# A change to a kernel

A Trainium2 kernel in raw Bass. Each change is traced through the code before it is run; then its result is given, and at the end why.

## The reference

~~~python
import numpy as np
import jax
import jax.numpy as jnp
def _softmax(x, axis=-1):
    return jax.nn.softmax(x, axis=axis)
def _gelu(x):
    return jax.nn.gelu(x, approximate=True)
def _silu(x):
    return jax.nn.silu(x)
def _sigmoid(x):
    return jax.nn.sigmoid(x)
def _layernorm(x, axis=-1, eps=1e-05):
    m = jnp.mean(x, axis=axis, keepdims=True)
    v = jnp.var(x, axis=axis, keepdims=True)
    return (x - m) / jnp.sqrt(v + eps)
def _scatter_add(tgt, idx, src, axis=0):
    return tgt.at[idx].add(src)
def _segment_sum(src, seg, n):
    return jax.ops.segment_sum(src, seg, n)
kernel_name = 'mk_rec_standalone_d1_rec_r8_f1486a'
def setup_inputs(seed: int=0):
    np.random.seed(seed)
    _w = jnp.asarray
    def _rec_inputs():
        import jax
        import jax.numpy as jnp
        _rk = jax.random.key(seed)
        r_feature = -0.0002422 + 0.999987 * jax.random.normal(jax.random.fold_in(_rk, 1), (2048, 200, 64), jnp.float32)
        return r_feature
    r_feature = _rec_inputs()
    def _L0_rec_setup():
        import jax, jax.numpy as jnp
        import numpy as np
        B, F, E = (256, 200, 64)
        key = jax.random.key(seed)
        k1, k2 = jax.random.split(key)
        feature = jax.random.normal(k1, (B, F, E), dtype=jnp.float32)
        weight = 0.01 * jax.random.normal(k2, (F, E, E), dtype=jnp.float32)
        return {'feature': feature, 'weight': weight}
    _L0_rec_all = _L0_rec_setup()
    _L0_rec_in = {k: v for k, v in _L0_rec_all.items() if k in ('weight',)}
    del _L0_rec_all
    return {'r_feature': r_feature, 'L0_rec_weight': _L0_rec_in['weight']}
def reference(r_feature, L0_rec_weight):
    import jax
    import jax.numpy as jnp
    def _L0_rec_ref(feature, weight):
        import jax, jax.numpy as jnp
        import numpy as np
        B, F, E = (256, 200, 64)
        bilinear = jnp.einsum('bie,ied->bid', feature, weight)
        out = jnp.einsum('bid,bjd->bij', bilinear, feature)
        return out
    y = _L0_rec_ref(r_feature, L0_rec_weight)
    return y
_drawn_inputs = setup_inputs
def setup_inputs(seed=0):
    import zlib
    import numpy as np
    out = dict(_drawn_inputs(seed))
    spreads = {}
    factors = {}
    for name, (base, spread) in spreads.items():
        noise = np.random.default_rng([zlib.crc32(name.encode()), seed]).standard_normal(out[name].shape)
        drawn = base * np.exp(spread * noise) if base else spread * noise
        out[name] = jnp.asarray(drawn.astype(out[name].dtype))
    for name, factor in factors.items():
        out[name] = (out[name] * factor).astype(out[name].dtype)
    return out
~~~

## The kernel

This version passes the check below.

~~~python
from contextlib import ExitStack
import concourse.bass as bass
from concourse import mybir
from concourse.alu_op_type import AluOpType as ALU
F32 = mybir.dt.float32
def feature_interaction(nc, feature, weight, out):
    B, F, E = feature.shape
    NB = 128
    BLOCKS = B // NB
    FH = F // 2
    GROUP = 8
    GROUPS = [GROUP] * (FH // GROUP) + [FH % GROUP]
    NG = len(GROUPS)
    XSLOTS = 5
    PB = 2
    SETS_B = NB // PB
    TILES = 3
    OSLOTS = 6
    XTSLOTS = 2
    FA = FH // 16 * 16
    AHEAD = 2
    assert 2 * E == 128 and B % NB == 0 and FH % GROUP and NG % 2 == 1
    assert PB * F <= 512 and OSLOTS % 2 == 0 and SETS_B % TILES == 1
    feature_v = feature.rearrange("b f e -> b (f e)")
    weight_v = weight.rearrange("(m h) e d -> h e m d", h=2)
    out_v = out.rearrange("b (m h) j -> m b (h j)", h=2)
    ctx = ExitStack()
    with ctx:
        def sbuf(name, shape):
            return ctx.enter_context(nc.sbuf_tensor(name, shape, F32))
        def sem(name):
            return ctx.enter_context(nc.semaphore(name))
        w = sbuf("w", [128, FH, E])
        ident = sbuf("ident", [128, 128])
        x = sbuf("x", [128, XSLOTS, 2 * GROUP * E])
        xt = sbuf("xt", [128, XTSLOTS, GROUP * NB])
        ft = sbuf("ft", [128, NB, F + 1])
        bl = sbuf("bl", [128, NB, FH])
        staging = sbuf("staging", [FH, OSLOTS, PB, 2, F])
        ps = [ctx.enter_context(nc.psum_tensor(f"ps{q}", [128, 2, 512], F32)) for q in range(4)]
        transpose_tile = [ps[3][:].rearrange("p a c -> p (a c)"), ps[2][:].rearrange("p a c -> p (a c)")]
        bilinear_tile = [ps[0][:].rearrange("p a c -> p (a c)"), ps[1][:].rearrange("p a c -> p (a c)")]
        w_loaded = [sem(f"w_loaded{g}") for g in range(NG)]
        x_loaded = [sem(f"x_loaded{i}") for i in range(XSLOTS)]
        ident_zero = sem("ident_zero")
        ident_ready = sem("ident_ready")
        transposed = sem("transposed")
        spread = sem("spread")
        swapped = sem("swapped")
        bilinear_done = sem("bilinear_done")
        bl_stored = sem("bl_stored")
        scores_done = sem("scores_done")
        staged_act = sem("staged_act")
        staged_dve = sem("staged_dve")
        out_written = [sem(f"out_written{i}") for i in range(OSLOTS)]
        rest_written = [sem(f"rest_written{i}") for i in range(OSLOTS // 2)]
        block = ctx.enter_context(nc.Block())
        def wait_staged(engine, n, s):
            if s % 2 == 0:
                engine.wait_ge(staged_act, n * (SETS_B // 2) + s // 2 + 1)
            else:
                engine.wait_ge(staged_dve, n * (SETS_B // 2) + s // 2 + 1)
        @block.sync
        def _(sp):
            def load_x(n, g):
                at = n * NG + g
                if at >= XSLOTS:
                    sp.wait_ge(transposed, at - XSLOTS + 1)
                size = 2 * E * GROUPS[g]
                sp.dma_start(x[:, at % XSLOTS, 0:size],
                             feature_v[n * NB:(n + 1) * NB, 2 * E * GROUP * g:2 * E * GROUP * g + size]
                             ).then_inc(x_loaded[at % XSLOTS], 16)
            def load_w(g):
                ms = slice(GROUP * g, GROUP * g + GROUPS[g])
                for h in range(2):
                    sp.dma_start(w[64 * h:64 * h + 64, ms, :], weight_v[h, :, ms, :]).then_inc(w_loaded[g], 16)
            def store(n, s):
                slot = (n * SETS_B + s) % OSLOTS
                wait_staged(sp, n, s)
                sp.dma_start(out_v[0:FA, n * NB + PB * s:n * NB + PB * (s + 1), :], staging[0:FA, slot]
                             ).then_inc(out_written[slot], 16)
                if s % 2:
                    wait_staged(sp, n, s - 1)
                    sp.dma_start(out_v[FA:FH, n * NB + PB * (s - 1):n * NB + PB * (s + 1), :],
                                 staging[FA:FH, slot - 1:slot + 1].rearrange("p s b h j -> p (s b) (h j)")
                                 ).then_inc(rest_written[slot // 2], 16)
            for g in range(XSLOTS):
                load_x(0, g)
                load_w(g)
            for n in range(BLOCKS):
                for g in range(NG):
                    if n == 0 and g + XSLOTS < NG:
                        load_w(g + XSLOTS)
                    if n * NG + g + XSLOTS < BLOCKS * NG:
                        load_x((n * NG + g + XSLOTS) // NG, (g + XSLOTS) % NG)
                for s in range(SETS_B):
                    store(n, s)
            for slot in range(OSLOTS):
                uses = (BLOCKS * SETS_B - slot + OSLOTS - 1) // OSLOTS
                sp.wait_ge(out_written[slot], 16 * uses)
                if slot % 2:
                    sp.wait_ge(rest_written[slot // 2], 16 * uses)
        @block.gpsimd
        def _(pool):
            nc.gpsimd.memset(ident[:], 0.0).then_inc(ident_zero, 1)
            pool.wait_ge(ident_zero, 1)
            nc.gpsimd.affine_select(out=ident[:], in_=ident[:], compare_op=ALU.not_equal, fill=1.0,
                                    base=0, pattern=[[-1, 128]], channel_multiplier=1
                                    ).then_inc(ident_ready, 1)
        @block.tensor
        def _(pe):
            def transposes(n, g):
                at = n * NG + g
                pe.wait_ge(x_loaded[at % XSLOTS], 16 * (at // XSLOTS + 1))
                if g >= 2:
                    pe.wait_ge(spread, n * NG + g - 1)
                elif g == 1 and n:
                    wait_staged(pe, n - 1, SETS_B - 2)
                for c in range(GROUPS[g]):
                    last = nc.tensor.transpose(transpose_tile[g % 2][:, NB * c:NB * (c + 1)],
                                               x[:, at % XSLOTS, 2 * E * c:2 * E * (c + 1)], ident[:])
                last.then_inc(transposed, 1)
            def bilinear(n, g):
                pe.wait_ge(spread, n * NG + g + 1)
                if n == 0:
                    pe.wait_ge(w_loaded[g], 32)
                if g >= 2:
                    pe.wait_ge(bl_stored, n * NG + g - 1)
                elif n:
                    wait_staged(pe, n - 1, SETS_B - 1 if g == 0 else SETS_B - 3)
                for c in range(GROUPS[g]):
                    m = GROUP * g + c
                    for h in range(2):
                        last = nc.tensor.matmul(bilinear_tile[g % 2][64 * h:64 * h + 64, NB * c:NB * (c + 1)],
                                                w[64 * h:64 * h + 64, m, :],
                                                xt[64 * h:64 * h + 64, (n * NG + g) % XTSLOTS, NB * c:NB * (c + 1)],
                                                start=True, stop=True)
                last.then_inc(bilinear_done, 1)
            def scores(n, s):
                if s == 0:
                    pe.wait_ge(swapped, (n + 1) * NG)
                    pe.wait_ge(bl_stored, (n + 1) * NG)
                if s >= TILES:
                    wait_staged(pe, n, s - TILES)
                for b in range(PB):
                    for h in range(2):
                        last = nc.tensor.matmul(ps[s % TILES][0:FH, h, F * b:F * (b + 1)],
                                                bl[64 * h:64 * h + 64, PB * s + b, :],
                                                ft[64 * h:64 * h + 64, PB * s + b, 1 - h:1 - h + F],
                                                start=True, stop=True)
                last.then_inc(scores_done, 1)
            pe.wait_ge(ident_ready, 1)
            for g in range(AHEAD):
                transposes(0, g)
            for n in range(BLOCKS):
                for g in range(NG):
                    bilinear(n, g)
                    if g + AHEAD < NG:
                        transposes(n, g + AHEAD)
                for s in range(SETS_B):
                    scores(n, s)
                if n + 1 < BLOCKS:
                    for g in range(AHEAD):
                        transposes(n + 1, g)
        def stage(engine, copy, staged, n, s):
            slot = (n * SETS_B + s) % OSLOTS
            engine.wait_ge(scores_done, n * SETS_B + s + 1)
            used = (n * SETS_B + s) // OSLOTS
            if used:
                engine.wait_ge(out_written[slot], 16 * used)
                engine.wait_ge(rest_written[slot // 2], 16 * used)
            copy(staging[:, slot, :, :, :].rearrange("p b h j -> p h b j"),
                 ps[s % TILES][0:FH, :, 0:PB * F].rearrange("p h (b j) -> p h b j", j=F)
                 ).then_inc(staged, 1)
        @block.scalar
        def _(act):
            def spread_out(n, g):
                at = n * NG + g
                act.wait_ge(transposed, at + 1)
                if at >= XTSLOTS:
                    act.wait_ge(bilinear_done, at - XTSLOTS + 1)
                    act.wait_ge(swapped, at - XTSLOTS + 1)
                nc.scalar.copy(xt[:, at % XTSLOTS, 0:NB * GROUPS[g]],
                               transpose_tile[g % 2][:, 0:NB * GROUPS[g]]).then_inc(spread, 1)
            def store_bl(n, g):
                act.wait_ge(bilinear_done, n * NG + g + 1)
                if g == 0 and n:
                    act.wait_ge(scores_done, n * SETS_B)
                pairs = bilinear_tile[g % 2][:, 0:NB * GROUPS[g]].rearrange("p (c b) -> p b c", b=NB)
                nc.scalar.copy(bl[:, :, GROUP * g:GROUP * g + GROUPS[g]], pairs).then_inc(bl_stored, 1)
            for n in range(BLOCKS):
                spread_out(n, 0)
                spread_out(n, 1)
                for g in range(NG):
                    store_bl(n, g)
                    if g + 2 < NG:
                        spread_out(n, g + 2)
                for s in range(0, SETS_B, 2):
                    stage(act, nc.scalar.copy, staged_act, n, s)
        @block.vector
        def _(dve):
            def swap(n, g):
                at = n * NG + g
                dve.wait_ge(spread, at + 1)
                if g == 0 and n:
                    dve.wait_ge(scores_done, n * SETS_B)
                lo, size = 2 * GROUP * g, 2 * GROUPS[g]
                pairs = xt[:, at % XTSLOTS, 0:NB * GROUPS[g]].rearrange("p (c b) -> p b c", b=NB)
                nc.vector.tensor_copy(ft[:, :, lo + 1:lo + size:2], pairs)
                nc.vector.tensor_copy(ft[64:128, :, lo:lo + size:2], pairs[0:64])
                nc.vector.tensor_copy(ft[0:64, :, lo + 2:lo + size + 1:2], pairs[64:128]).then_inc(swapped, 1)
            for n in range(BLOCKS):
                for g in range(NG):
                    swap(n, g)
                for s in range(1, SETS_B, 2):
                    stage(dve, nc.vector.tensor_copy, staged_dve, n, s)
def kernel(r_feature, L0_rec_weight):
    import numpy as np
    import concourse.bacc as bacc
    from concourse.bass_utils import run_bass_kernel_spmd
    nc = bacc.Bacc("TRN2", target_bir_lowering=False, num_devices=1, dynamic_dma_scratch_size=256)
    feature = np.ascontiguousarray(r_feature)
    weight = np.ascontiguousarray(L0_rec_weight)
    B, F, _ = feature.shape
    feature_dram = nc.dram_tensor("feature_dram", feature.shape, F32, kind="ExternalInput").ap()
    weight_dram = nc.dram_tensor("weight_dram", weight.shape, F32, kind="ExternalInput").ap()
    out_dram = nc.dram_tensor("out_dram", (B, F, F), F32, kind="ExternalOutput").ap()
    feature_interaction(nc, feature_dram, weight_dram, out_dram)
    done = run_bass_kernel_spmd(nc, [{"feature_dram": feature, "weight_dram": weight}], core_ids=[0])
    return done.results[0]["out_dram"]
~~~

## The check

Each version is built for the chip and then run in the instruction-level simulator with its race detector on. The run must end, and the outputs must be finite and agree with the reference within bounds. A version can fail by a data race, a semaphore race, a deadlock, NaN or inf, wrong values, a read of memory that it has not written, or a refusal by the build. The simulator fills memory that was never written with NaN and refuses most reads of bytes that still belong to an earlier tile.

## Change 1, to the kernel above

~~~diff
--- before.py
+++ after.py
@@ -8,22 +8,25 @@
     NB = 128
     BLOCKS = B // NB
     FH = F // 2
-    GROUP = 8
-    GROUPS = [GROUP] * (FH // GROUP) + [FH % GROUP]
-    NG = len(GROUPS)
-    XSLOTS = 5
+    C = 4
+    R = 4
+    NG = FH // C
+    QUADS = NB // R
     PB = 2
     SETS_B = NB // PB
+    XSLOTS = 6
     TILES = 3
-    OSLOTS = 6
-    XTSLOTS = 2
+    OSLOTS = 12
+    WSLOTS = 4
+    WG = 2
     FA = FH // 16 * 16
-    AHEAD = 2
-    assert 2 * E == 128 and B % NB == 0 and FH % GROUP and NG % 2 == 1
-    assert PB * F <= 512 and OSLOTS % 2 == 0 and SETS_B % TILES == 1
+    assert 2 * E == 128 and B % NB == 0 and FH % C == 0 and NG <= QUADS and R == 2 * PB
+    assert PB * F <= 512 and C * NB == 512 and OSLOTS % 2 == 0 and (BLOCKS * QUADS) % WSLOTS == 0
     feature_v = feature.rearrange("b f e -> b (f e)")
     weight_v = weight.rearrange("(m h) e d -> h e m d", h=2)
     out_v = out.rearrange("b (m h) j -> m b (h j)", h=2)
+    group_at = {t * 7 // 6: t for t in range(NG)}
+    assert len(group_at) == NG and max(group_at) < QUADS - 2 and all(k >= t for k, t in group_at.items())
     ctx = ExitStack()
     with ctx:
         def sbuf(name, shape):
@@ -32,69 +35,86 @@
             return ctx.enter_context(nc.semaphore(name))
         w = sbuf("w", [128, FH, E])
         ident = sbuf("ident", [128, 128])
-        x = sbuf("x", [128, XSLOTS, 2 * GROUP * E])
-        xt = sbuf("xt", [128, XTSLOTS, GROUP * NB])
-        ft = sbuf("ft", [128, NB, F + 1])
-        bl = sbuf("bl", [128, NB, FH])
+        x = sbuf("x", [128, XSLOTS, 2 * C * E])
+        xt = sbuf("xt", [128, QUADS, QUADS, C, R])
+        bl = sbuf("bl", [128, NB, NB])
+        win = sbuf("win", [128, WSLOTS, R, F + 1])
         staging = sbuf("staging", [FH, OSLOTS, PB, 2, F])
-        ps = [ctx.enter_context(nc.psum_tensor(f"ps{q}", [128, 2, 512], F32)) for q in range(4)]
-        transpose_tile = [ps[3][:].rearrange("p a c -> p (a c)"), ps[2][:].rearrange("p a c -> p (a c)")]
-        bilinear_tile = [ps[0][:].rearrange("p a c -> p (a c)"), ps[1][:].rearrange("p a c -> p (a c)")]
-        w_loaded = [sem(f"w_loaded{g}") for g in range(NG)]
+        ps = [ctx.enter_context(nc.psum_tensor(f"ps{q}", [128, 2, 512], F32)) for q in range(TILES)]
+        tp = ctx.enter_context(nc.psum_tensor("tp", [128, 512], F32))
+        bp = ctx.enter_context(nc.psum_tensor("bp", [128, 512], F32))
+        tp_first = [tp[:], ps[0][:, 0, :], ps[0][:, 1, :]]
+        bp_first = [bp[:], ps[1][:, 0, :], ps[1][:, 1, :]]
+        w_loaded = [sem(f"w_loaded{i}") for i in range((NG + WG - 1) // WG)]
         x_loaded = [sem(f"x_loaded{i}") for i in range(XSLOTS)]
         ident_zero = sem("ident_zero")
         ident_ready = sem("ident_ready")
         transposed = sem("transposed")
-        spread = sem("spread")
-        swapped = sem("swapped")
+        xt_stored = sem("xt_stored")
         bilinear_done = sem("bilinear_done")
         bl_stored = sem("bl_stored")
+        own_filled = sem("own_filled")
+        win_filled = sem("win_filled")
         scores_done = sem("scores_done")
         staged_act = sem("staged_act")
         staged_dve = sem("staged_dve")
         out_written = [sem(f"out_written{i}") for i in range(OSLOTS)]
         rest_written = [sem(f"rest_written{i}") for i in range(OSLOTS // 2)]
         block = ctx.enter_context(nc.Block())
-        def wait_staged(engine, n, s):
+        def transpose_tile(n, t):
+            return tp_first[t % 3] if n == 0 else tp[:]
+        def bilinear_tile(n, t):
+            return bp_first[t % 3] if n == 0 else bp[:]
+        def group_of_xt(n, t):
+            return xt[:, t, :, :, :] if n % 2 == 0 else xt[:, :, t, :, :]
+        def quad_of_xt(n, k):
+            return xt[:, 0:NG, k, :, :] if n % 2 == 0 else xt[:, k, 0:NG, :, :]
+        def group_of_bl(n, t):
+            if n % 2 == 0:
+                return bl[:, C * t:C * (t + 1), :]
+            return bl[:, :, C * t:C * (t + 1)].rearrange("p b c -> p c b")
+        def rows_of_bl(n, b):
+            return bl[:, 0:FH, b] if n % 2 == 0 else bl[:, b, 0:FH]
+        def wait_staged(engine, s):
             if s % 2 == 0:
-                engine.wait_ge(staged_act, n * (SETS_B // 2) + s // 2 + 1)
+                engine.wait_ge(staged_act, s // 2 + 1)
             else:
-                engine.wait_ge(staged_dve, n * (SETS_B // 2) + s // 2 + 1)
+                engine.wait_ge(staged_dve, s // 2 + 1)
         @block.sync
         def _(sp):
-            def load_x(n, g):
-                at = n * NG + g
+            def load_x(at):
+                n, t = at // NG, at % NG
                 if at >= XSLOTS:
                     sp.wait_ge(transposed, at - XSLOTS + 1)
-                size = 2 * E * GROUPS[g]
-                sp.dma_start(x[:, at % XSLOTS, 0:size],
-                             feature_v[n * NB:(n + 1) * NB, 2 * E * GROUP * g:2 * E * GROUP * g + size]
+                sp.dma_start(x[:, at % XSLOTS, :],
+                             feature_v[n * NB:(n + 1) * NB, 2 * C * E * t:2 * C * E * (t + 1)]
                              ).then_inc(x_loaded[at % XSLOTS], 16)
-            def load_w(g):
-                ms = slice(GROUP * g, GROUP * g + GROUPS[g])
+            def load_w(i):
+                ms = slice(WG * C * i, min(WG * C * (i + 1), FH))
                 for h in range(2):
-                    sp.dma_start(w[64 * h:64 * h + 64, ms, :], weight_v[h, :, ms, :]).then_inc(w_loaded[g], 16)
-            def store(n, s):
-                slot = (n * SETS_B + s) % OSLOTS
-                wait_staged(sp, n, s)
-                sp.dma_start(out_v[0:FA, n * NB + PB * s:n * NB + PB * (s + 1), :], staging[0:FA, slot]
+                    sp.dma_start(w[64 * h:64 * h + 64, ms, :], weight_v[h, :, ms, :]).then_inc(w_loaded[i], 16)
+            def store(s):
+                slot = s % OSLOTS
+                wait_staged(sp, s)
+                sp.dma_start(out_v[0:FA, PB * s:PB * (s + 1), :], staging[0:FA, slot]
                              ).then_inc(out_written[slot], 16)
                 if s % 2:
-                    wait_staged(sp, n, s - 1)
-                    sp.dma_start(out_v[FA:FH, n * NB + PB * (s - 1):n * NB + PB * (s + 1), :],
+                    wait_staged(sp, s - 1)
+                    sp.dma_start(out_v[FA:FH, PB * (s - 1):PB * (s + 1), :],
                                  staging[FA:FH, slot - 1:slot + 1].rearrange("p s b h j -> p (s b) (h j)")
                                  ).then_inc(rest_written[slot // 2], 16)
-            for g in range(XSLOTS):
-                load_x(0, g)
-                load_w(g)
+            for t in range(NG + XSLOTS - 1):
+                if t % WG == 0 and t < NG:
+                    load_w(t // WG)
+                load_x(t)
             for n in range(BLOCKS):
-                for g in range(NG):
-                    if n == 0 and g + XSLOTS < NG:
-                        load_w(g + XSLOTS)
-                    if n * NG + g + XSLOTS < BLOCKS * NG:
-                        load_x((n * NG + g + XSLOTS) // NG, (g + XSLOTS) % NG)
-                for s in range(SETS_B):
-                    store(n, s)
+                for k in range(QUADS):
+                    store(n * SETS_B + 2 * k)
+                    store(n * SETS_B + 2 * k + 1)
+                    if k in group_at:
+                        at = (n + 1) * NG + group_at[k] + XSLOTS - 1
+                        if at < BLOCKS * NG:
+                            load_x(at)
             for slot in range(OSLOTS):
                 uses = (BLOCKS * SETS_B - slot + OSLOTS - 1) // OSLOTS
                 sp.wait_ge(out_written[slot], 16 * uses)
@@ -109,63 +129,71 @@
                                     ).then_inc(ident_ready, 1)
         @block.tensor
         def _(pe):
-            def transposes(n, g):
-                at = n * NG + g
+            def transposes(n, t):
+                at = n * NG + t
                 pe.wait_ge(x_loaded[at % XSLOTS], 16 * (at // XSLOTS + 1))
-                if g >= 2:
-                    pe.wait_ge(spread, n * NG + g - 1)
-                elif g == 1 and n:
-                    wait_staged(pe, n - 1, SETS_B - 2)
-                for c in range(GROUPS[g]):
-                    last = nc.tensor.transpose(transpose_tile[g % 2][:, NB * c:NB * (c + 1)],
+                if n:
+                    pe.wait_ge(xt_stored, at)
+                elif t >= 3:
+                    pe.wait_ge(xt_stored, t - 2)
+                for c in range(C):
+                    last = nc.tensor.transpose(transpose_tile(n, t)[:, NB * c:NB * (c + 1)],
                                                x[:, at % XSLOTS, 2 * E * c:2 * E * (c + 1)], ident[:])
                 last.then_inc(transposed, 1)
-            def bilinear(n, g):
-                pe.wait_ge(spread, n * NG + g + 1)
+            def bilinear(n, t):
+                at = n * NG + t
+                pe.wait_ge(xt_stored, at + 1)
                 if n == 0:
-                    pe.wait_ge(w_loaded[g], 32)
-                if g >= 2:
-                    pe.wait_ge(bl_stored, n * NG + g - 1)
-                elif n:
-                    wait_staged(pe, n - 1, SETS_B - 1 if g == 0 else SETS_B - 3)
-                for c in range(GROUPS[g]):
-                    m = GROUP * g + c
+                    pe.wait_ge(w_loaded[t // WG], 32)
+                    if t >= 3:
+                        pe.wait_ge(bl_stored, t - 2)
+                else:
+                    pe.wait_ge(bl_stored, at)
+                features = group_of_xt(n, t)
+                for c in range(C):
                     for h in range(2):
-                        last = nc.tensor.matmul(bilinear_tile[g % 2][64 * h:64 * h + 64, NB * c:NB * (c + 1)],
-                                                w[64 * h:64 * h + 64, m, :],
-                                                xt[64 * h:64 * h + 64, (n * NG + g) % XTSLOTS, NB * c:NB * (c + 1)],
+                        last = nc.tensor.matmul(bilinear_tile(n, t)[64 * h:64 * h + 64, NB * c:NB * (c + 1)],
+                                                w[64 * h:64 * h + 64, C * t + c, :],
+                                                features[64 * h:64 * h + 64, :, c, :],
                                                 start=True, stop=True)
                 last.then_inc(bilinear_done, 1)
-            def scores(n, s):
-                if s == 0:
-                    pe.wait_ge(swapped, (n + 1) * NG)
+            def scores(n, k, i):
+                s = n * SETS_B + 2 * k + i
+                if k == 0 and i == 0:
                     pe.wait_ge(bl_stored, (n + 1) * NG)
+                if i == 0:
+                    pe.wait_ge(win_filled, n * QUADS + k + 1)
                 if s >= TILES:
-                    wait_staged(pe, n, s - TILES)
+                    wait_staged(pe, s - TILES)
                 for b in range(PB):
                     for h in range(2):
                         last = nc.tensor.matmul(ps[s % TILES][0:FH, h, F * b:F * (b + 1)],
-                                                bl[64 * h:64 * h + 64, PB * s + b, :],
-                                                ft[64 * h:64 * h + 64, PB * s + b, 1 - h:1 - h + F],
+                                                rows_of_bl(n, R * k + PB * i + b)[64 * h:64 * h + 64],
+                                                win[64 * h:64 * h + 64, (n * QUADS + k) % WSLOTS, PB * i + b,
+                                                    1 - h:1 - h + F],
                                                 start=True, stop=True)
                 last.then_inc(scores_done, 1)
             pe.wait_ge(ident_ready, 1)
-            for g in range(AHEAD):
-                transposes(0, g)
+            transposes(0, 0)
+            transposes(0, 1)
+            for t in range(NG):
+                if t + 2 < NG:
+                    transposes(0, t + 2)
+                bilinear(0, t)
+            transposes(1, 0)
             for n in range(BLOCKS):
-                for g in range(NG):
-                    bilinear(n, g)
-                    if g + AHEAD < NG:
-                        transposes(n, g + AHEAD)
-                for s in range(SETS_B):
-                    scores(n, s)
-                if n + 1 < BLOCKS:
-                    for g in range(AHEAD):
-                        transposes(n + 1, g)
-        def stage(engine, copy, staged, n, s):
-            slot = (n * SETS_B + s) % OSLOTS
-            engine.wait_ge(scores_done, n * SETS_B + s + 1)
-            used = (n * SETS_B + s) // OSLOTS
+                for k in range(QUADS):
+                    at = (n + 1) * NG + group_at[k] if k in group_at else BLOCKS * NG
+                    scores(n, k, 0)
+                    if at + 1 < BLOCKS * NG:
+                        transposes((at + 1) // NG, (at + 1) % NG)
+                    scores(n, k, 1)
+                    if at < BLOCKS * NG:
+                        bilinear(n + 1, group_at[k])
+        def stage(engine, copy, staged, s):
+            slot = s % OSLOTS
+            engine.wait_ge(scores_done, s + 1)
+            used = s // OSLOTS
             if used:
                 engine.wait_ge(out_written[slot], 16 * used)
                 engine.wait_ge(rest_written[slot // 2], 16 * used)
@@ -174,46 +202,62 @@
                  ).then_inc(staged, 1)
         @block.scalar
         def _(act):
-            def spread_out(n, g):
-                at = n * NG + g
-                act.wait_ge(transposed, at + 1)
-                if at >= XTSLOTS:
-                    act.wait_ge(bilinear_done, at - XTSLOTS + 1)
-                    act.wait_ge(swapped, at - XTSLOTS + 1)
-                nc.scalar.copy(xt[:, at % XTSLOTS, 0:NB * GROUPS[g]],
-                               transpose_tile[g % 2][:, 0:NB * GROUPS[g]]).then_inc(spread, 1)
-            def store_bl(n, g):
-                act.wait_ge(bilinear_done, n * NG + g + 1)
-                if g == 0 and n:
-                    act.wait_ge(scores_done, n * SETS_B)
-                pairs = bilinear_tile[g % 2][:, 0:NB * GROUPS[g]].rearrange("p (c b) -> p b c", b=NB)
-                nc.scalar.copy(bl[:, :, GROUP * g:GROUP * g + GROUPS[g]], pairs).then_inc(bl_stored, 1)
+            def store_xt(n, t):
+                act.wait_ge(transposed, n * NG + t + 1)
+                if n:
+                    act.wait_ge(own_filled, (n - 1) * QUADS + t + 1)
+                nc.scalar.copy(group_of_xt(n, t),
+                               transpose_tile(n, t).rearrange("p (c k r) -> p k c r", c=C, r=R)
+                               ).then_inc(xt_stored, 1)
+            def store_bl(n, t):
+                act.wait_ge(bilinear_done, n * NG + t + 1)
+                if n:
+                    act.wait_ge(scores_done, (n - 1) * SETS_B + 2 * t + 2)
+                nc.scalar.copy(group_of_bl(n, t), bilinear_tile(n, t).rearrange("p (c b) -> p c b", c=C)
+                               ).then_inc(bl_stored, 1)
+            store_xt(0, 0)
+            store_xt(0, 1)
+            for t in range(NG):
+                if t + 2 < NG:
+                    store_xt(0, t + 2)
+                store_bl(0, t)
+            store_xt(1, 0)
             for n in range(BLOCKS):
-                spread_out(n, 0)
-                spread_out(n, 1)
-                for g in range(NG):
-                    store_bl(n, g)
-                    if g + 2 < NG:
-                        spread_out(n, g + 2)
-                for s in range(0, SETS_B, 2):
-                    stage(act, nc.scalar.copy, staged_act, n, s)
+                for k in range(QUADS):
+                    at = (n + 1) * NG + group_at[k] if k in group_at else BLOCKS * NG
+                    stage(act, nc.scalar.copy, staged_act, n * SETS_B + 2 * k)
+                    if at + 1 < BLOCKS * NG:
+                        store_xt((at + 1) // NG, (at + 1) % NG)
+                    if at < BLOCKS * NG:
+                        store_bl(n + 1, group_at[k])
         @block.vector
         def _(dve):
-            def swap(n, g):
-                at = n * NG + g
-                dve.wait_ge(spread, at + 1)
-                if g == 0 and n:
-                    dve.wait_ge(scores_done, n * SETS_B)
-                lo, size = 2 * GROUP * g, 2 * GROUPS[g]
-                pairs = xt[:, at % XTSLOTS, 0:NB * GROUPS[g]].rearrange("p (c b) -> p b c", b=NB)
-                nc.vector.tensor_copy(ft[:, :, lo + 1:lo + size:2], pairs)
-                nc.vector.tensor_copy(ft[64:128, :, lo:lo + size:2], pairs[0:64])
-                nc.vector.tensor_copy(ft[0:64, :, lo + 2:lo + size + 1:2], pairs[64:128]).then_inc(swapped, 1)
-            for n in range(BLOCKS):
-                for g in range(NG):
-                    swap(n, g)
-                for s in range(1, SETS_B, 2):
-                    stage(dve, nc.vector.tensor_copy, staged_dve, n, s)
+            def fill_own(q):
+                n, k = q // QUADS, q % QUADS
+                if k == 0:
+                    dve.wait_ge(xt_stored, (n + 1) * NG)
+                if q >= WSLOTS:
+                    dve.wait_ge(scores_done, 2 * (q - WSLOTS) + 2)
+                nc.vector.tensor_copy(win[:, q % WSLOTS, :, 1:F + 1:2].rearrange("p r (g c) -> p r g c", c=C),
+                                      quad_of_xt(n, k).rearrange("p g c r -> p r g c")
+                                      ).then_inc(own_filled, 1)
+            def fill_other(q):
+                dve.wait_ge(own_filled, q + 1)
+                slot = q % WSLOTS
+                nc.vector.tensor_copy(win[64:128, slot, :, 0:F:2], win[0:64, slot, :, 1:F + 1:2])
+                nc.vector.tensor_copy(win[0:64, slot, :, 2:F + 1:2], win[64:128, slot, :, 1:F + 1:2]
+                                      ).then_inc(win_filled, 1)
+            LAST = BLOCKS * QUADS
+            for q in range(WSLOTS - 1):
+                fill_own(q)
+                if q:
+                    fill_other(q - 1)
+            for q in range(LAST):
+                if q + WSLOTS - 1 < LAST:
+                    fill_own(q + WSLOTS - 1)
+                if q + WSLOTS - 2 < LAST:
+                    fill_other(q + WSLOTS - 2)
+                stage(dve, nc.vector.tensor_copy, staged_dve, 2 * q + 1)
 def kernel(r_feature, L0_rec_weight):
     import numpy as np
     import concourse.bacc as bacc
~~~

### Trace

1. The diff, hunk by hunk.
   - Constants: C=4, R=4, NG=25, QUADS=32, SETS_B=64, XSLOTS=6, OSLOTS=12, WSLOTS=4, BLOCKS=16. `group_at` maps a quad k to a group t.
   - Buffers: `ft` goes; `xt` becomes a whole block [128,32,32,4,4], `bl` becomes [128,128,128], and `win` has four slots. PSUM is `ps` ×3, `tp` and `bp`.
   - Semaphores: `spread` and `swapped` become `xt_stored`, `own_filled` and `win_filled`.
   - Helpers: the `xt` and `bl` layouts alternate with the parity of n.
   - SP: load order and flat set numbers.
   - PE: a prologue for block 0, then scores of block n interleaved with block n+1's transposes and bilinears.
   - ACT: `store_xt` and `store_bl` in the same interleave.
   - DVE: `fill_own`, `fill_other` and odd stages.

2. Space. Per partition: w 25600, ident 512, x 12288, xt 65536, bl 65536, win 12864, staging 38400; the total is 220736 bytes. The old total was 25600+512+20480+8192+102912+51200+19200 = 228096, so SBUF use shrinks. PSUM is 6+1+1 = 8 banks, the whole of it. This fits.

3. `group_at`: t*7//6 gives 0,1,2,3,4,5,7,…, with t=23 at k=26 and t=24 at k=28. Keys are distinct, the maximum 28 < 30, and k ≥ t. The other asserts hold: 100%4=0, 25≤32, 4=2·2, 400≤512, 512%4=0.

4. Operands. `features[64h:64h+64, :, c, :]` is [64,32,4], 128 columns. `rows_of_bl` has a step of 128 elements for even n and unit step for odd n. The `fill_own` copy is [p,4,25,4] on both sides, since `1:F+1:2` is 100 elements. All partitions come from dim 0. `fill_other` moves 64 partitions between halves, with one tensor input each. No illegal operand appears.

5. Does `win` hold everything scores read? For h=0, columns 1..200 on partitions 0..63: odd ones come from `fill_own`, even 2..200 from the second copy. For h=1, columns 0..199 on 64..127: odd from `fill_own`, even 0..198 from the first copy. The same-engine read is covered by `dve.wait_ge(own_filled, q + 1)`. Slot reuse is guarded by `scores_done, 2*(q - WSLOTS) + 2`, which is both sets of the old quad. This closes.

6. `bl` reuse. Block 1 group t writes last-index columns 4t..4t+3, which in block 0 are the rows of quad t. `act.wait_ge(scores_done, (n - 1) * SETS_B + 2 * t + 2)` covers both sets of that quad; later quads read other columns. Block 2 writes first indices 4t..4t+3, block 1's quad t. The alternation is sound.

7. PSUM. In block 0, `tp_first` cycles tp, ps0a, ps0b, with reuse three groups later guarded by `xt_stored, t - 2`; `bp_first` is alike with `bl_stored`. Scores of set 0 into ps0 follow `bl_stored` 25 and `win_filled` 1, which itself needs `xt_stored` 25. Later, `transposes` waits `xt_stored, at` and `bilinear` waits `bl_stored, at`, each the previous use. Score tiles wait for set s−3. No bank is shared unordered.

8. x loads. The preload covers at=0..29; at=29 needs `transposed` 24. In the loop, k=0 of block 0 loads at=30 with `transposed` ≥ 25, reached before scores start. PE needs at=26 at that k, already loaded. `x_loaded` counts rise by 16 per slot use, each gated by the earlier use's transposes. `w_loaded[12]` covers 96:100 and gets 32. These close.

9. `xt` reuse against the DVE read. Block 1 group t writes `xt[:, :, t]`, which is block 0's quad t in every group. `act.wait_ge(own_filled, (n - 1) * QUADS + t + 1)` ensures quad t has been copied to `win`. The DVE reader is covered.

10. `xt` has a second reader: `bilinear` on PE. Can `store_xt(n, ·)` overwrite data that a bilinear of block n−1 still needs? For n=1, t=0 ACT runs `store_bl(0, 24)` first, which waits `bilinear_done` 25, so the prologue is safe. Now take n=2, t=0. At k=28 of block 0, at = 25+24 = 49 and at+1 = 50, which is block 2 group 0. PE order is scores(0,28,0), `transposes(2, 0)`, scores(0,28,1), `bilinear(1, 24)`. ACT order is stage(56), `store_xt(2, 0)`, `store_bl(1, 24)`. So the ACT write precedes the wait on `bilinear_done` 50.

11. Addresses of that pair. `bilinear(1, 24)` reads `xt[:, :, 24, :, :]`, indices [0..31, 24]. `store_xt(2, 0)` writes `xt[:, 0, :, :, :]`, indices [0, 0..31]. They share [0, 24]: 16 floats on all 128 partitions, block 1's group 24 for quad 0.

12. Does anything order them indirectly? `store_xt(2, 0)` waits `transposed` 51, raised by `transposes(2, 0)`, which PE issues before `bilinear(1, 24)`. It also waits `own_filled` 33, raised by `fill_own(32)`. DVE issues that at loop q=29, after stage(57), which waits `scores_done` 58. `fill_own(32)` itself waits `xt_stored` 50 and `scores_done` 2·28+2 = 58. Value 58 is raised by scores(0,28,1), the PE instruction group just before `bilinear(1, 24)`. No wait in the chain needs anything later on PE, and the bilinear's own waits are only `xt_stored` 50 and `bl_stored` 49. The write and the reads are unordered in both directions.

13. Timing could favour the matmuls, since DVE must stage one set and fill a quad before ACT may write, but that is no ordering. The Trainium skill's architecture page says the engines run in parallel and synchronise only through semaphores. The same pair recurs at each later block boundary up to block 15.

14. Is there a hang at this place? ACT blocks at k=28 until `own_filled` 33. PE set 57 needs set 54 staged, already done by ACT; DVE then stages 57 and runs `fill_own(32)`, for which `xt_stored` 50 came at k=26. ACT is released. At the end, n=14 with at+1 = 400 is skipped. No cycle.

15. Weighing. Space, shapes, window contents, `bl` and PSUM hold. The one fault is the write after read on `xt` between `bilinear(1, 24)` and `store_xt(2, 0)`, present in the semaphore graph on every schedule. The forecast is that the race detector reports it; wrong values would follow only if the ACT write actually arrived early.

Verdict before the run: it fails with a data race (chance of passing: 8 in 100).

### Result

The version failed with a data race.

~~~text
RaceCondition: Single-core race (core 0)
WRITE(xt) without proper synchronization with prior op READ(xt) which is PE instruction #829, but this WRITE is only synchronized with PE instructions through #828.
Prior Instruction I-5106 :  PE Matmult wait:S[bl_stored]>=49 out=[dt.float32@bp_set:[[512, 64], [1, 128]]] in=[dt.float32@xt_set+384:[[16384, 64], [512, 32], [1, 4]], dt.float32@w_set+6144:[[6400, 64], [1, 64]]] start_tensor_calc=True stop_tensor_calc=True tile_size=(64, 64) tile_position=(0, 0) 
Current Instruction I-16391 : ACT TensorCopy wait:S[own_filled]>=33 out=[dt.float32@xt_set:[[16384, 128], [1, 512]]] in=[dt.float32@tp_set:[[512, 128], [4, 32], [128, 4], [1, 4]]]  update:S[xt_stored]++1
~~~

## Trying a fix

Steps 10 to 12 found this: WRITE(xt) is `store_xt(2, 0)` with `own_filled` 33, and PE #829 is the first matmul of `bilinear(1, 24)`, `bl_stored` 49, offset 384 = 24·16. The repair must make `store_xt` wait for every bilinear of the preceding block.

~~~diff
--- before.py
+++ after.py
@@ -206,4 +206,5 @@
                 act.wait_ge(transposed, n * NG + t + 1)
                 if n:
+                    act.wait_ge(bilinear_done, n * NG)
                     act.wait_ge(own_filled, (n - 1) * QUADS + t + 1)
                 nc.scalar.copy(group_of_xt(n, t),
~~~

`bilinear_done` 50 is raised by the last matmul of `bilinear(1, 24)`, so the write follows all its reads. The risk is a deadlock: ACT now stops at k=28 before `store_bl(1, 24)`. PE needs only `xt_stored` 50, `bl_stored` 49 and set 54 staged, all given by ACT earlier, and DVE can stage 55 and fill windows without it. No cycle appears, later groups wait on a count already reached, and no space is added. A pass is likely. Chance of passing: 91 in 100.

The patched version passed the check.

The run confirms that the added wait cures the race; the patched version was not run on a chip. It gives up the chance for ACT to store group 50 while `bilinear(1, 24)` runs. From block 2 on, group 0's store of each block needs the wait, because it overwrites bytes of every group of the preceding block. The later groups' stores follow it on ACT and find the count already reached. The forecast's "PE needs only" is false: scores at k=28 also wait for `win_filled` 29 and for set 53 staged, and `transposes(2, 0)` for `x_loaded`, all reachable.

## Why change 1 failed

The rule comes from the code and the message: only semaphores order ACT's overwrite of `xt` against PE's reads. Before the change, `spread_out` had `act.wait_ge(bilinear_done, at - XTSLOTS + 1)` beside its wait for `swapped`, so both readers were covered. The change kept a wait for the window copy alone.

The Trainium skill's architecture page calls unsynchronised access to one memory a real hazard. Whether ACT would overtake the matmuls on a chip is not run.

The trace in hindsight. The forecast of the trace was right. Steps 10 to 12 decided it: the ACT order at k=28, the shared index [0, 24], and the chain from `own_filled` 33 to `scores_done` 58.

Recounted: 220736 and 228096 bytes, keys 26 and 28, loads 0..29, `transposed` 51, `fill_own(32)` at q=29.

The race settles step 10's question. The patched version leaves the window copies, the `bl` alternation, the PSUM guards and the x loads as they were, so its pass supports steps 5 to 8 in the simulator, and step 9 as to the DVE reader. Step 14's claim of no hang for the failing order was not tested, since the race stopped that run; the patched order, with ACT waiting longer at k=28, did run to its end. Step 13's timing stays open.

To carry over. When a buffer becomes whole-block and is rewritten in an alternating layout, list every reader of the old data. At each block boundary, check that each overwrite is ordered, directly or through other waits, after every old read of the bytes it replaces: here, among others, the matmuls of all the old block's groups, as well as the window copy of the one quad.
